# A change to a kernel

A Trainium2 kernel in raw Bass. Each change is traced through the code before it is run; then its result is given, and at the end why.

## The inputs

The reference program's inputs, by name, type and shape:

~~~text
x: float32 [64, 32, 512]
cond_128: float32 [64, 128]
fside_S_0: float32 [32]
L0_cond_W0: float32 [128, 128]
L0_cond_b0: float32 [128]
L0_cond_W1: float32 [128, 128]
L0_cond_b1: float32 [128]
L0_cond_W2: float32 [128, 8]
L0_cond_b2: float32 [8]
L0_cond_weight: float32 [8, 32, 32, 1]
L0_cond_bias_k: float32 [8, 32]
L0_attn_in_proj_w: float32 [10304, 512]
L0_attn_conv_weight: float32 [6144, 4]
L0_attn_conv_bias: float32 [6144]
L0_attn_dt_bias: float32 [64]
L0_attn_A_log: float32 [64]
L0_attn_D: float32 [64]
L0_attn_norm_weight: float32 [4096]
L0_attn_out_proj_w: float32 [512, 4096]
L0_cond2_weight: float32 [32, 8, 9]
L0_cond2_c_weight: float32 [32, 128]
L0_ffn_weight: float32 [512, 512]
L0_ffn_bias: float32 [512]
L0_ffn_centroids: float32 [64, 512]
L0_ffn_assignments: int32 [512]
~~~

## The kernel

This version passes the check below. Parts that the changes do not touch are left out, as marked.

~~~python
from contextlib import ExitStack
import concourse.bass as bass
from concourse import mybir
from concourse.alu_op_type import AluOpType as ALU
F32 = mybir.dt.float32
FR = mybir.dt.float32r
I32 = mybir.dt.int32
ACT = mybir.ActivationFunctionType
AX = mybir.AxisListType
NT = 16
NS = 32
XP = 520
RW = 3
RO = 2
C_ID, C_U, C_GM, C_WM, C_ONE, C_R, C_V, C_B4, C_T16, C_IOTA, C_END = 0, 128, 256, 384, 512, 640, 768, 800, 804, 820, 821
P_CW, P_CB, P_D, P_NW, P_B0, P_B1, P_DTB, P_AL, P_FS, P_END = 0, 192, 240, 272, 304, 305, 306, 307, 308, 309
ATANH = (0.3333333366025886, 0.19999853166420317, 0.14296178984803795, 0.10853288028800023, 0.11612164156967222)
GELU_IN = 128 + 128 + 64 + 8
class Queue:
    def __init__(self, book, step=1):
        self.items, self.book = [], book
    def wait(self, kind, key):
        self.items.append(("wait", kind, key))
    def op(self, fn, kind=None, key=None, step=1):
        if kind is not None:
            events = self.book.setdefault(kind, {})
            assert key not in events, (kind, key)
            events[key] = (len(events) + 1) * step
        self.items.append(("op", fn, kind, step))
    def emit(self, eng, sems):
        seen = {}
        for it in self.items:
            if it[0] == "wait":
                v = self.book[it[1]][it[2]]
                if seen.get(it[1], 0) < v:
                    eng.wait_ge(sems[it[1]], v)
                    seen[it[1]] = v
            else:
                ins = it[1](eng)
                if it[2] is not None:
                    ins.then_inc(sems[it[2]], it[3])
def adaln_attn_ffn_kernel(nc, x, emb, gin, b2, wbank, biask, w_in, w_dt, w_out, prm, cst, cw4, ctxw,
                          w_ffn, b_ffn, asg, x2s, out):
    ctx = ExitStack()
    with ctx:
        def sb(name, shape, dt=F32):
            return ctx.enter_context(nc.sbuf_tensor(name, shape, dt))
        acc = sb("acc", [128, NT, XP])
# ... lines 49 to 54 left out
        yh = sb("yh", [128, 2, 512], FR)
# ... lines 56 to 81 left out
        y = sb("y", [128, 2, 512])
        yq = sb("yq", [128, 512])
        yg = sb("yg", [128, 512])
        ysum = sb("ysum", [128, 256])
        yss = sb("yss", [128, 2, 128])
# ... lines 87 to 89 left out
        C = sb("C", [128, C_END])
        P = sb("P", [128, P_END])
        AW = sb("AW", [128, NT, 32])
        bd2 = sb("bd", [128, 2, 128])
        abh2 = sb("ab", [64, 2, 128], FR)
        sm = sb("sm", [64, 64])
        scol = sb("scol", [128, 1])
        gin_t = y[:, 0, 0:GELU_IN]
        w4 = sb("w4", [128, 3, 32])
        cxb = sb("cxb", [128, NT])
        s4 = sb("s4", [128, 8])
        pmx = sb("pmx", [128, 64])
        ex = sb("ex", [128, 2, 64])
        PS = ctx.enter_context(nc.psum_tensor("PS", [128, 8, 512], F32))
        PP, PT, PG, PY, PO = (0, 1, 4), 2, 3, (5, 6), (7, 7, 5, 6)
        SEG = (7, 6)
# ... lines 106 to 111 left out
        def bc(a, *shape):
            return a.to_broadcast(list(shape))
        sp.op(lambda e: e.dma_start(gin_t, gin), "ld_g", 0, 16)
        sp.op(lambda e: e.dma_start(P[:, :], prm), "ld_p", 0, 16)
# ... lines 116 to 121 left out
        for T in range(4):
            sp.op(lambda e, T=T: e.dma_start(acc[:, T, 4:516], x[T]), f"ld_x0{T}", 0, 16)
        early = RW
        for m in range(early):
            sp.op(lambda e, m=m: e.dma_start(rw[:, m, :], w_in[m]), f"ld_w{m}", (0, m), 16)
        sp.op(lambda e: e.dma_start(cb[:, 0, 0:256], w_dt), "ld_wd", 0, 16)
        sp.op(lambda e: e.dma_start(y[:, 1, 0:96], cw4), "ld_c4", 0, 16)
        sp.op(lambda e: e.dma_start(yq[:, 0:128], ctxw), "ld_cx", 0, 16)
        for c in range(1, 4):
            sp.op(lambda e, c=c: e.dma_start(acc[:, 4 * c:4 * c + 4, 4:516], x[4 * c:4 * c + 4].rearrange("t p d -> p t d")),
                  f"ld_x{c}", 0, 16)
        def load_w(u, m):
            q = 10 * u + m
            if q >= RW:
                qq = q - RW
                sp.wait("w_lo", (qq // 10, qq % 10))
                sp.wait("w_hi", (qq // 10, qq % 10))
            sp.op(lambda e: e.dma_start(rw[:, q % RW, :], w_in[(10 * (u % 8) + m)]), f"ld_w{q % RW}", (u, m), 16)
        def load_o(u, j):
            q = 4 * u + j
            if q >= RO:
                qq = q - RO
                sp.wait("o_lo", (qq // 4, qq % 4))
                sp.wait("o_hi", (qq // 4, qq % 4))
            sp.op(lambda e: e.dma_start(ro[:, q % RO, :], w_out[4 * (u % 8) + j]), f"ld_o{q % RO}", (u, j), 16)
        def split_w_hi(u, m):
            q = 10 * u + m
            act.wait(f"ld_w{q % RW}", (u, m))
            if u >= 1:
                act.wait("proj", (2 * u - 1, m))
            act.op(lambda e: e.copy(wh[:, m, :], rw[:, q % RW, :]), "w_hi", (u, m))
        def split_w_lo(u, m):
            q = 10 * u + m
            pool.wait("w_hi", (u, m))
            pool.op(lambda e: e.tensor_tensor(wl[:, m, :], rw[:, q % RW, :], f(wh[:, m, :]), ALU.subtract), "w_lo", (u, m))
        def split_o_hi(u, j):
            q, c = 4 * u + j, P_NW + 4 * (u % 8) + j
            act.wait(f"ld_o{q % RO}", (u, j))
            if u >= 1:
                act.wait("O", (2 * u - 1, 3))
            act.op(lambda e: e.mul(oh[:, j, :], ro[:, q % RO, :], P[:, c:c + 1]), "o_hi", (u, j))
        def split_o_lo(u, j):
            q, c = 4 * u + j, P_NW + 4 * (u % 8) + j
            dve.wait("o_hi", (u, j))
            dve.op(lambda e: e.scalar_tensor_tensor(out=ol[:, j, :], in0=ro[:, q % RO, :], scalar=P[:, c:c + 1],
                                                    in1=f(oh[:, j, :]), op0=ALU.mult, op1=ALU.subtract), "o_lo", (u, j))
        dve.op(lambda e: e.memset(mh[:, :], -0.5), "mh", 0)
        dve.op(lambda e: e.memset(Lt[:, 0:512], 1.0), "fill", 0)
        dve.wait("fill", 0)
        dve.op(lambda e: e.tensor_copy(yh[:, 0, :], Lt[:, 0:512]), "ones", 0)
        def keep_busy(times):
            pe.wait("ones", 0)
            for _ in range(times):
                pe.op(lambda e: e.matmul(PS[:, SEG[0], :], yh[:, 0, 0:128], yh[:, 0, :], start=True, stop=True))
        act.wait("mh", 0)
        act.op(lambda e: e.activation(s4[:, 7:8], mh[:, 0:1], ACT.Gelu), "table", 0)
        dve.op(lambda e: e.memset(acc[:, :, 0:4], 0.0), "pad", 0)
        dve.op(lambda e: e.memset(acc[:, :, 516:520], 0.0), "pad", 1)
        dve.wait("ld_c", 0)
        dve.op(lambda e: e.tensor_copy(onr, C[0:64, C_ONE:C_ONE + 128]), "uf", 0)
        dve.op(lambda e: e.tensor_copy(uf[:, :], C[:, C_U:C_U + 128]), "uf", 1)
        W0, W1, eT, W2 = gin_t[:, 0:128], gin_t[:, 128:256], gin_t[:, 256:320], gin_t[:, 320:328]
        h1, h2 = yg[:, 0:64], yg[:, 64:128]
        keep_busy(4)
        pe.wait("ld_g", 0)
        pe.op(lambda e: e.matmul(PS[:, PT, 0:64], W0, eT, start=True, stop=True), "mlp", 0)
        act.wait("mlp", 0)
        act.wait("ld_p", 0)
        act.op(lambda e: e.activation(h1, PS[:, PT, 0:64], ACT.Gelu, bias=P[:, P_B0:P_B0 + 1]), "mlpa", 0)
        keep_busy(1)
        pe.wait("mlpa", 0)
        pe.op(lambda e: e.matmul(PS[:, PG, 0:64], W1, h1, start=True, stop=True), "mlp", 1)
        act.wait("mlp", 1)
        act.op(lambda e: e.activation(h2, PS[:, PG, 0:64], ACT.Gelu, bias=P[:, P_B1:P_B1 + 1]), "mlpa", 1)
        keep_busy(1)
        pe.wait("mlpa", 1)
        pe.op(lambda e: e.matmul(PS[0:64, PT, 0:8], h2, W2, start=True, stop=True), "mlp", 2)
        dve.wait("mlp", 2)
        dve.wait("ld_b2", 0)
        lg, eb, att, nm1, sm1, rc1 = sm[:, 8:16], sm[:, 16:24], sm[:, 24:32], sm[:, 32:33], sm[:, 33:34], sm[:, 34:35]
        dve.op(lambda e: e.tensor_tensor(lg, PS[0:64, PT, 0:8], b2t, ALU.add), "sx", 0)
        dve.wait("sx", 0)
        dve.op(lambda e: e.tensor_reduce(nm1, lg, AX.X, ALU.max, negate=True), "sx", 1)
        act.wait("sx", 1)
        act.op(lambda e: e.activation(eb, lg, ACT.Exp, bias=nm1, accum_out=sm1), "sxe", 0)
        dve.wait("sxe", 0)
        dve.op(lambda e: e.reciprocal(rc1, sm1), "sx", 2)
        dve.wait("sx", 2)
        dve.op(lambda e: e.tensor_scalar(att, eb, rc1, None, ALU.mult), "sx", 3)
        dve.wait("sx", 3)
        attx = cb[0:64, 1, 0:128].rearrange("p (t k) -> p t k", t=16)
        dve.op(lambda e: e.tensor_tensor(attx, bc(att.rearrange("p (o k) -> p o k", o=1), 64, 16, 8),
                                         bc(C[0:64, C_T16:C_T16 + 16].rearrange("p (t o) -> p t o", o=1), 64, 16, 8),
                                         ALU.mult), "sx", 4)
        keep_busy(6)
        pe.wait("sx", 4)
        pe.wait("ld_bk", 0)
        pe.op(lambda e: e.matmul(PS[:, PY[0], 0:128], C[0:64, C_R:C_R + 128], cb[0:64, 1, 0:128], start=True, stop=True), "mix", 0)
        pe.op(lambda e: e.transpose(PS[0:8, PY[1], 0:64], att, C[0:64, C_ID:C_ID + 64]), "mix", 1)
        attr = big[:, 4096:4224].rearrange("p (t k) -> p t k", t=16)
        attT = pb[0:8, 64:128]
        dve.wait("mix", 0)
        dve.op(lambda e: e.tensor_copy(big[:, 4096:4224], PS[:, PY[0], 0:128]), "mx", 0)
        dve.wait("mix", 1)
        dve.op(lambda e: e.tensor_copy(attT, PS[0:8, PY[1], 0:64]), "mx", 1)
        keep_busy(1)
        pe.wait("mx", 1)
        pe.op(lambda e: e.matmul(PS[0:64, PG, 64:96], attT, bkt, start=True, stop=True), "mix", 2)
        def mixing_weights_pool(c):
            pool.wait("mx", 0)
            pool.wait("ld_wb", 0)
            tmp = big[:, 1024 * c:1024 * c + 1024].rearrange("p (t o k) -> p t o k", t=4, o=32)
            pool.op(lambda e: e.tensor_tensor(
                tmp, bc(attr[:, 4 * c:4 * c + 4, :].rearrange("p t (o k) -> p t o k", o=1), 128, 4, 32, 8),
                bc(wb.rearrange("p (u o) k -> p u o k", u=1), 128, 4, 32, 8), ALU.mult), "mxp", (c, 8))
            for k in (4, 2, 1):
                dst = tmp[:, :, :, 0:k] if k > 1 else AW[:, 4 * c:4 * c + 4, :].rearrange("p t (o k) -> p t o k", k=1)
                pool.wait("mxp", (c, 2 * k))
                pool.op(lambda e, k=k, dst=dst: e.tensor_tensor(dst, tmp[:, :, :, 0:k], tmp[:, :, :, k:2 * k], ALU.add),
                        "mxp", (c, k))
        def mixing_weights_part(T, c):
            n = c - T
            attp = PS[:, PY[0], 0:128].rearrange("p (t k) -> p t k", t=16)
            tmp = big[:, 256 * T:256 * c].rearrange("p (t o k) -> p t o k", t=n, o=32)
            dve.op(lambda e: e.tensor_tensor(
                tmp, bc(attp[:, T:c, :].rearrange("p t (o k) -> p t o k", o=1), 128, n, 32, 8),
                bc(wb.rearrange("p (u o) k -> p u o k", u=1), 128, n, 32, 8), ALU.mult), "mxt", T)
            dve.wait("mxt", T)
            dve.op(lambda e: e.tensor_reduce(AW[:, T:c, :], tmp, AX.X, ALU.add), "awt", T)
        def bias_split():
            dve.wait("mix", 2)
            dve.op(lambda e: e.tensor_copy(agbh, PS[0:64, PG, 64:96]), "mx", 2)
            dve.wait("mx", 2)
            dve.op(lambda e: e.tensor_tensor(agbl, PS[0:64, PG, 64:96], f(agbh), ALU.subtract), "mx", 3)
        def side_inputs():
            dve.wait("ld_c4", 0)
            dve.op(lambda e: e.tensor_tensor(w4[:, :, :].rearrange("p q o -> p (q o)"), y[:, 1, 0:96], C[:, C_WM:C_WM + 96],
                                             ALU.mult), "w4", 0)
            pe.wait("ld_cx", 0)
            pe.wait("mx", 0)
            pe.op(lambda e: e.matmul(PS[:, PY[0], 128:192], yq[:, 0:128], eT, start=True, stop=True), "cx", 0)
            cxt = yq[:, 128:192].rearrange("p (t b) -> p t b", b=4)
            dve.wait("cx", 0)
            dve.op(lambda e: e.tensor_tensor(cxt, PS[:, PY[0], 128:192].rearrange("p (t b) -> p t b", b=4),
                                             bc(C[:, C_B4:C_B4 + 4].rearrange("p (o b) -> p o b", o=1), 128, 16, 4), ALU.mult),
                   "cxm", 0)
            dve.wait("cxm", 0)
            dve.op(lambda e: e.tensor_reduce(yq[:, 192:208], cxt, AX.X, ALU.add), "cxm", 1)
            dve.wait("cxm", 1)
            dve.op(lambda e: e.tensor_scalar(cxb[:, :], yq[:, 192:208], P[:, P_FS:P_FS + 1], None, ALU.add), "cxm", 2)
        def dt_weights():
            act.wait("ld_wd", 0)
            act.op(lambda e: e.copy(wdh[:, :], cb[:, 0, 0:256]), "wd", 0)
            dve.wait("wd", 0)
            dve.op(lambda e: e.tensor_tensor(wdl[:, :], cb[:, 0, 0:256], f(wdh[:, :]), ALU.subtract), "wdl", 0)
        def decay_rates():
            dve.wait("ld_p", 0)
            dve.op(lambda e: e.tensor_scalar(s4[:, 0:1], P[:, P_AL:P_AL + 1], 80.0, None, ALU.min), "al", 0)
            act.wait("al", 0)
            act.op(lambda e: e.activation(s4[:, 1:2], s4[:, 0:1], ACT.Exp), "rate", 0)
            dve.wait("rate", 0)
            dve.op(lambda e: e.tensor_scalar(scol[:, :], s4[:, 1:2], -1.0, None, ALU.mult), "al", 1)
        def X_bank(T):
            return (PT, PO[0], PY[1], PP[2], PY[0], PO[0], PY[1], PY[0])[T] if T < 8 else PT
        def X_dve(T):
            bd = bd2[:, T % 2, :]
            if T >= 2:
                dve.wait("X", T - 2)
            dve.wait(*(("awt", min(T, 1)) if T < 4 else ("mxp", (T // 4, 1))))
            dve.op(lambda e: e.tensor_tensor(
                bd.rearrange("p (b o) -> p b o", b=4), bc(AW[:, T:T + 1, :], 128, 4, 32),
                bc(C[:, C_B4:C_B4 + 4].rearrange("p (b o) -> p b o", o=1), 128, 4, 32), ALU.mult), "bd", T)
            dve.wait("mx", 3)
            for b, src, kind in ((abh2, agbh, "ab"), (abl2, agbl, "abl")):
                dve.op(lambda e, b=b, src=src: e.tensor_tensor(
                    b[:, T % 2, :].rearrange("p (b o) -> p b o", b=4), bc(f(src).rearrange("p (u o) -> p u o", u=1), 64, 4, 32),
                    bc(C[0:64, C_ID + 4 * T:C_ID + 4 * T + 4].rearrange("p (b o) -> p b o", o=1), 64, 4, 32), ALU.mult), kind, T)
        def X_pe(T, free):
            bd, bank = bd2[:, T % 2, :], X_bank(T)
            pe.wait("uf", 0)
            pe.wait("bd", T)
            pe.wait("ab", T)
            pe.wait("abl", T)
            pe.wait(f"ld_x0{T}" if T < 4 else f"ld_x{T // 4}", 0)
            for w in free:
                pe.wait(*w)
            for b, first in ((abh2, True), (abl2, False)):
                pe.op(lambda e, b=b, first=first: e.matmul(PS[:, bank, :].rearrange("p (k t) -> p k t", k=4), onr,
                                                           bc(b[:, T % 2, :].rearrange("p (k t) -> p k t", k=1), 64, 4, 128),
                                                           start=first, stop=False))
            for k in range(4):
                fn = lambda e, k=k: e.matmul(PS[:, bank, 128 * k:128 * k + 128], acc[:, T, 4 + 128 * k:132 + 128 * k],
                                             bd, start=False, stop=(k == 3))
                pe.op(fn, "X", T) if k == 3 else pe.op(fn)
        def X_split(T, dst_h=None):
            a = 128 * (T % 8)
            src = PS[:, X_bank(T), :].rearrange("p (k t) -> p k t", k=4)
            act.wait("X", T)
            act.op(lambda e: e.copy(xh[:, :, a:a + 128], src), "xh", T)
            dve.wait("xh", T)
            dve.op(lambda e: e.tensor_tensor(xl[:, :, a:a + 128], src, f(xh[:, :, a:a + 128]), ALU.subtract), "xl", T)
        def D_bank(b):
            return PT if b == 0 else PY[0]
        def D_pe(b, free):
            a = 512 * (b % 2)
# ... lines 327 to 342 left out
            def step(fn):
                if count[0]:
                    dve.wait("dch", (b, count[0] - 1))
                dve.op(fn, "dch", (b, count[0]))
                count[0] += 1
# ... lines 348 to 362 left out
            def plus_max():
                dve.wait("dre", (b, 0))
                step(lambda e: e.scalar_tensor_tensor(out=dr[:, :], in0=dr[:, :], scalar=2.0, in1=d, op0=ALU.mult, op1=ALU.add))
            def last():
                dve.wait("al", 1)
                dve.wait("dch", (b, count[0] - 1))
                dve.op(lambda e: e.tensor_scalar(da[:, :], dr[:, :], scol[:, :], -120.0, ALU.mult, ALU.max), "dsp", b)
# ... lines 370 to 378 left out
        def DT_pe(b, free):
            pe.wait("dsp", b)
            for w in free:
                pe.wait(*w)
            for i, src in enumerate((dr[:, 0:128], dr[:, 128:256], da[:, 0:128], da[:, 128:256])):
                fn = lambda e, i=i, src=src: e.transpose(PS[:, SEG[0], 128 * i:128 * i + 128], src, ident)
                pe.op(fn, "DT", b) if i == 3 else pe.op(fn)
        def DT_split(b):
            a = 4 * (b % 2)
            turned = lambda t: t[:, a:a + 4, :].rearrange("p (r i) c -> p i r c", r=2)
            dt, av_ = (PS[:, SEG[0], k:k + 256].rearrange("p (i r c) -> p i r c", i=2, r=2) for k in (0, 256))
            act.wait("DT", b)
            act.op(lambda e: e.copy(turned(dtt), dt), "dtt", b)
            act.op(lambda e: e.copy(turned(ah), av_), "ah", b)
            dve.wait("ah", b)
            dve.op(lambda e: e.tensor_tensor(turned(al), av_, f(turned(ah)), ALU.subtract), "alo", b)
        shared = [("mx", 3)]
        def who(n):
            return n // 16, (n % 16) // 2, n % 2
# ... lines 398 to 419 left out
        def evac(n, m):
# ... lines 421 to 424 left out
            if m < 6:
# ... lines 426 to 429 left out
                if z == 0:
                    act.wait("mx", 1)
                    act.wait("wd", 0)
                    act.wait("mix", 2)
# ... lines 434 to 437 left out
            else:
                act.wait(*(("yg", (n - 1, 3)) if n >= 1 else ("mxp", (3, 1))))
                act.op(lambda e: e.activation(gate[:, m - 6, :], PS[:, bank, :], ACT.Silu), "ev", (n, m))
        def taps(n, m):
# ... lines 442 to 468 left out
        def xsd_op(n, j):
            half, g, tb = who(n)
            act.wait("silu", (n, 2 + j))
            act.wait(*(("y", (n - 1, 3)) if n >= 1 else ("mxp", (3, 1))))
            c = P_D + 4 * g + j
            act.op(lambda e: e.mul(xsd[:, j, :], xs[:, j, :], P[:, c:c + 1]), "xsd", (n, j))
# ... lines 475 to 487 left out
        def seg(n):
# ... lines 489 to 493 left out
            for r in range(2):
                if n >= 1:
                    pe.wait("acc", (n - 1, 1 + 2 * r))
                else:
                    pe.wait("xl", 5 + r)
# ... lines 499 to 501 left out
        def expo(n):
            for r in range(2):
                act.wait("seg", (n, r))
                if n >= 1:
                    act.wait("M", (n - 1, 3))
                act.op(lambda e, r=r: e.activation(Lt[:, 512 * r:512 * r + 512], PS[:, SEG[r], :], ACT.Exp), "L", (n, r))
# ... lines 508 to 539 left out
        def M_dve(n, i):
            r = i % 2
            if i >= 2 or n >= 1:
                dve.wait("Y", divmod(4 * n + i - 2, 4))
            dve.wait("L", (n, i // 2))
            dve.wait("Gm", (n, i))
            dve.op(lambda e: e.tensor_tensor(
                Mb[:, r], bc(Lt[:, 256 * i:256 * i + 256].rearrange("p (h o t) -> p h o t", h=8, o=1), 128, 8, 4, 32),
                bc(gmt[:, r, :].rearrange("p (o q t) -> p o q t", o=1, q=4), 128, 8, 4, 32), ALU.mult), "M", (n, i))
        def Y(n, i):
# ... lines 550 to 556 left out
            elif n >= 1:
                pe.wait("acc", (n - 1, 2))
            if i == 0 and n in block_at:
                pe.wait("dsp", block_at[n])
# ... lines 561 to 565 left out
        def y_dve(n, i):
# ... lines 567 to 570 left out
            if z == 0:
                dve.wait("cx", 0)
            if z == 1:
                dve.wait("w4", 0)
            if z >= 2:
                dve.wait("yq", divmod(z - 2, 4))
                dve.wait("yg", divmod(z - 2, 4))
            dve.op(lambda e: e.tensor_tensor(y[:, r, :].rearrange("p (j t) -> p j t", j=4),
                                             PS[:, PY[r], :].rearrange("p (j t) -> p j t", j=4),
# ... lines 580 to 583 left out
            if z >= 1:
                dve.wait("yl", divmod(z - 1, 4))
            dve.op(lambda e: e.tensor_tensor(yg[:, :].rearrange("p (j t) -> p j t", j=4),
                                             y[:, r, :].rearrange("p (j t) -> p j t", j=4),
                                             gate[:, :, a:a + 128], ALU.mult), "yg", (n, i))
        def y_act(n, i):
            z, r = 4 * n + i, i % 2
# ... lines 591 to 593 left out
            if z >= 1:
                act.wait("ys1", divmod(z - 1, 4))
            act.op(lambda e: e.activation(yq[:, :], y[:, r, :], ACT.Square), "yq", (n, i))
            act.wait("yg", (n, i))
            act.wait("seg", (n, 1))
            if z >= 2:
                act.wait("O", divmod(z - 2, 4))
            act.op(lambda e: e.copy(yh[:, r, :], yg[:, :]), "yh", (n, i))
        def y_pool(n, i):
            z, r = 4 * n + i, i % 2
            pool.wait("yq", (n, i))
            if z >= 1:
                pool.wait("ys2", divmod(z - 1, 4))
            pool.op(lambda e: e.tensor_tensor(ysum[:, :], yq[:, 0:256], yq[:, 256:512], ALU.add), "ys1", (n, i))
            pool.wait("ys1", (n, i))
            if z >= 2:
                pool.wait("S", divmod(z - 2, 4))
            pool.op(lambda e: e.tensor_tensor(yss[:, r, :], ysum[:, 0:128], ysum[:, 128:256], ALU.add), "ys2", (n, i))
            pool.wait("yh", (n, i))
            pool.op(lambda e: e.tensor_tensor(yl[:, r, :], yg[:, :], f(yh[:, r, :]), ALU.subtract), "yl", (n, i))
        def S(n, i):
            z, r = 4 * n + i, i % 2
            pe.wait("ys2", (n, i))
            pe.wait(*shared[0])
            shared[0] = ("var", (n, i))
            pe.op(lambda e: e.matmul(PS[:, PG, 256 + 128 * r:384 + 128 * r], yss[:, r, :], C[:, C_ONE:C_ONE + 128],
                                     start=True, stop=True), "S", (n, i))
        def rstd_dve(n, i):
            z, r = 4 * n + i, i % 2
            dve.wait("S", (n, i))
            if z >= 4:
                dve.wait("rs", divmod(z - 4, 4))
            dve.op(lambda e: e.tensor_scalar(vr[:, i:i + 1], PS[:, PG, 256 + 128 * r:257 + 128 * r], 1.0 / 512.0, 1e-5,
                                             ALU.mult, ALU.add), "var", (n, i))
        def rstd_pool(n, i):
            z = 4 * n + i
            pool.wait("var", (n, i))
            pool.wait("mh", 0)
            if z >= 4:
                pool.wait("acc", divmod(z - 4, 4))
            pool.op(lambda e: e.tensor_tensor(rs[:, i:i + 1], vr[:, i:i + 1], mh[:, 0:1], ALU.pow), "rs", (n, i))
        def O(n, i):
            z, r, u = 4 * n + i, i % 2, n // 2
            pe.wait("yh", (n, i))
            pe.wait("yl", (n, i))
            pe.wait("o_lo", (u, 3))
            if i == 0:
                pe.wait("L", (n, 0))
            elif i == 1:
                pe.wait("acc", (n, 0))
            else:
                pe.wait("y", (n, i))
# ... lines 646 to 648 left out
            q = 0
            for j in range(4):
                for v, w in ((yh, oh), (yh, ol), (yl, oh)):
                    fn = lambda e, j=j, v=v, w=w, q=q: e.matmul(PS[:, PO[i], :], v[:, r, 128 * j:128 * j + 128], w[:, j, :],
                                                                start=(q == 0), stop=(q == 11))
                    pe.op(fn, "O", (n, i)) if q == 11 else pe.op(fn)
                    q += 1
        def add_out(n, i):
            half, g, tb = who(n)
            T, r = 8 * half + 4 * tb + i, i % 2
            dve.wait("O", (n, i))
            dve.wait("rs", (n, i))
            dve.wait("X", T)
            if n >= 2 and g >= 1:
                dve.wait("acc", (n - 2, i))
            dve.op(lambda e: e.scalar_tensor_tensor(out=acc[:, T, 4:516], in0=PS[:, PO[i], :], scalar=rs[:, i:i + 1],
                                                    in1=acc[:, T, 4:516], op0=ALU.mult, op1=ALU.add), "acc", (n, i))
        dve.wait("ld_wb", 0)
        dve.wait("mx", 0)
        mixing_weights_part(0, 1)
        bias_split()
        X_dve(0)
        mixing_weights_part(1, 4)
        keep_busy(6)
        for T in range(4):
            if T < 3:
                X_dve(T + 1)
            X_pe(T, [("mx", 1)] if T else [("sx", 0)])
            X_split(T)
            split_w_hi(0, T)
            split_w_lo(0, T)
        mixing_weights_pool(1)
        dt_weights()
        decay_rates()
        side_inputs()
        pace0 = (0, 7, 6, 0, 0, 0, 0, 7, 6, 0)
        pace = (0, 0, 0, 0, 0, 0, 0, 7, 6, 0)
        block_at = {0: 1, 15: 2, 16: 3}
        def X_tile(T, n):
            free = [{4: ("cxm", 0), 5: ("xl", 1), 6: ("xl", 2), 7: ("xl", 4)}.get(T, ("xl", T - 1))]
            if n >= 1:
                free.append(("dtx", (n - 1, 3)))
            X_pe(T, free)
            X_split(T)
        def stage(n):
            real, prev = n < NS, n >= 1
            b = block_at.get(n)
            chain = D_chain(0) if n == 0 else []
            for m in range(10 if real else 7):
                lag = 1
                if b is not None and 0 <= m - lag <= 3:
                    X_dve(4 * b + m - lag)
                if prev:
                    when = dict(O=(1, 3, 4, 5), rstd=(2, 4, 5, 6), acc=(2, 4, 5, 6)) if real else dict(O=(1, 2, 3, 4), rstd=(2, 3, 4, 5),
                                                                                                   acc=(2, 3, 4, 5))
                    at = lambda kind: [i for i in range(4) if when[kind][i] == m]
                    for i in at("rstd"):
# ... lines 706 to 711 left out
                    if m <= 1:
                        A_dve(n - 1, m + 2)
                        M_dve(n - 1, m + 2)
                    for i in at("acc"):
                        add_out(n - 1, i)
                if real:
# ... lines 718 to 732 left out
                if real:
# ... lines 734 to 737 left out
                    if n == 0 and m < 6:
                        split_w_hi(0, m + 4)
                        split_w_lo(0, m + 4)
                    if m < 6:
# ... lines 742 to 753 left out
                    if n % 2 == 1 and n < NS - 1:
                        split_w_hi(n // 2 + 1, m)
                        split_w_lo(n // 2 + 1, m)
                if n == 0 and m in (2, 3):
# ... lines 758 to 761 left out
                if b is not None:
                    if 1 <= m - lag <= 4:
                        X_tile(4 * b + m - 1 - lag, n)
                    if m == 6:
                        D_pe(b, [("acc", (n - 1, 2))] if n >= 1 else [("xl", 7)])
                        chain.extend(D_chain(b))
                if prev:
# ... lines 769 to 788 left out
                if n == NS:
# ... lines 790 to 793 left out
                    if m >= 2:
                        second(m - 2)
        end_n = NS - 1
        def last_acc(T):
            return ("acc", (16 * (T // 8) + 14 + (T // 4) % 2, T % 4))
        def store_x2(T):
            sp.wait(*last_acc(T))
            sp.wait("pad", 1)
            sp.op(lambda e: e.dma_start(x2s[T], acc[:, T, :]), f"sx{T // 4}", T, 16)
        def G_of(T):
            w = (wh, wl)[(T % 4) // 2][:, :, :].rearrange("p a b -> p (a b)").bitcast(F32)
            return w[:, 2068 * (T % 2):2068 * (T % 2) + 2068].rearrange("p (b c) -> p b c", b=4)
        def load_G(T):
            sp.wait(f"sx{T // 4}", 4 * (T // 4) + 3)
            if T < 4:
                sp.wait("proj", (end_n, 4 if T % 2 == 0 else 8))
            else:
                sp.wait("cv", T - 4)
            for j in range(4):
                src = bass.AP(x2s.tensor, T * 128 * XP + j, [[XP, 32], [32 * XP, 4], [1, 517]])
                sp.op(lambda e, j=j, src=src: e.dma_start(G_of(T)[32 * j:32 * j + 32], src), f"ld_G{T % 4}", (T, j), 16)
        xhf = xh[:, :, :].rearrange("p a b -> p (a b)")
        xlf = xl[:, :, :].rearrange("p a b -> p (a b)")
        fh = xhf[:, 0:2304].rearrange("p (k c) -> p k c", k=4)
        fl = xlf[:, 0:2304].rearrange("p (k c) -> p k c", k=4)
        rwf = rw[:, :, :].rearrange("p a b -> p (a b)")
        rof = ro[:, :, :].rearrange("p a b -> p (a b)")
        raws = (rwf[:, 0:576], rwf[:, 576:1152], rof[:, 0:576], rwf[:, 0:576])
        bB = pb[:, :]
        asi, asf, ohf = xs[0:64, 2, :].bitcast(I32), xs[0:64, 3, :], Lt[0:64, 0:512]
        LATE = 10
        def x3_slot(high, T):
            if T < LATE:
                return (xhf if high else xlf)[:, 2304 + 512 * (T % 3):2816 + 512 * (T % 3)]
            if T < LATE + 4:
                return (oh if high else ol)[:, T - LATE, :]
            return (yh if high else yl)[:, T - LATE - 4, :]
        for u in range(16):
            if u == 0:
                for m in range(early, 10):
                    load_w(0, m)
            for j in range(4):
                load_o(u, j)
            if u < 15:
                for m in range(10):
                    load_w(u + 1, m)
            if u == 8:
                for T in range(8):
                    store_x2(T)
        sp.wait("w_lo", (15, 9))
        for k in (0, 1):
            sp.op(lambda e, k=k: e.dma_start(raws[k], w_ffn[k]), f"ld_f{k}", 0, 16)
        sp.wait("o_lo", (15, 3))
        sp.op(lambda e: e.dma_start(raws[2], w_ffn[2]), "ld_f2", 0, 16)
        load_G(0)
# ... lines 849 to 852 left out
        sp.op(lambda e: e.dma_start(raws[3], w_ffn[3]), "ld_f3", 0, 16)
        sp.wait("silu", (end_n, 5))
        sp.op(lambda e: e.dma_start(bB, b_ffn), "ld_bf", 0, 16)
        sp.wait("T", (end_n, 3))
        for j in range(4):
            sp.wait("xsd", (end_n, j))
        sp.op(lambda e: e.dma_start(asi, asg), "ld_as", 0, 16)
        for T in range(8, 12):
            store_x2(T)
        def weights2(k):
            act.wait(f"ld_f{k}", 0)
            act.wait("proj", (end_n, 9))
            act.op(lambda e: e.copy(fh[:, k, :], raws[k]), "fh", k)
            pool.wait("fh", k)
            pool.op(lambda e: e.tensor_tensor(fl[:, k, :], raws[k], f(fh[:, k, :]), ALU.subtract), "fl", k)
        def one_hot():
            dve.wait("ld_as", 0)
            dve.op(lambda e: e.tensor_copy(asf, asi), "oh0", 0)
            dve.wait("oh0", 0)
            dve.wait("M", (end_n, 3))
            dve.op(lambda e: e.tensor_scalar(ohf, asf, C[0:64, C_IOTA:C_IOTA + 1], None, ALU.is_equal), "oh1", 0)
            dve.op(lambda e: e.memset(pmx[:, :], 0.0), "pm", -1)
        spots = [big[:, 2048 + 512 * T:2560 + 512 * T] for T in range(14)] + [dtx[:, 0, :], dtx[:, 1, :]]
        qs = sb("qs", [128, NT])
        def conv2(T):
            bank = PP[T % 2]
            pe.wait(f"ld_G{T % 4}", (T, 3))
            if T >= 2:
                pe.wait("x3", T - 2)
            else:
                pe.wait("ev", (end_n, 8 + T))
            G = G_of(T)
            for q, off in enumerate((0, 4, 5)):
# ... lines 886 to 889 left out
        def x3_act(T):
            act.wait("cv", T)
            if T >= 2:
                act.wait("xt", T - 2)
            else:
                act.wait("T", (end_n, 3))
            act.op(lambda e: e.activation(xs[:, T % 2, :], PS[:, PP[T % 2], :], ACT.Identity, bias=cxb[:, T:T + 1]), "x3", T)
        def turn(T):
            pe.wait("x3", T)
            if T >= 1:
                pe.wait("x3l", T - 1)
            else:
                pe.wait("dtx", (end_n, 3))
            for k in range(4):
                fn = lambda e, k=k: e.transpose(PS[:, PT, 128 * k:128 * k + 128], xs[:, T % 2, 128 * k:128 * k + 128], ident)
                pe.op(fn, "xt", T) if k == 3 else pe.op(fn)
        def x3_split(T):
            act.wait("xt", T)
            if T >= LATE:
                act.wait("O", (end_n, 3))
            elif T >= 3:
                act.wait("ff", (T - 3, 0))
            act.op(lambda e: e.copy(x3_slot(True, T), PS[:, PT, :]), "x3h", T)
            dve.wait("x3h", T)
            dve.op(lambda e: e.tensor_tensor(x3_slot(False, T), PS[:, PT, :], f(x3_slot(True, T)), ALU.subtract), "x3l", T)
        FB = ((SEG[0], PP[2]), PY)
        def ffn_bank(T, c):
            if c == 0 and T >= LATE + 2:
                return (PP[0], PP[1], FB[0][1], FB[1][1])[T - LATE - 2]
            return FB[T % 2][c]
        def ffn(T, c):
            bank = ffn_bank(T, c)
            pe.wait("x3l", T)
            pe.wait("fl", 3)
            if c == 0 and T >= LATE + 4:
                pe.wait("dn", (T, 1))
            elif c == 0 and T >= LATE + 2:
                pe.wait("x3", T + 2)
            elif T >= 2:
                pe.wait("dn", (T - 2, c))
            else:
                pe.wait("acc", (end_n, 1) if T == 0 else (end_n, 3))
            q = 0
            for k in range(4):
                for v, w in ((True, fh), (True, fl), (False, fh)):
                    fn = lambda e, k=k, v=v, w=w, q=q: e.matmul(
                        PS[:, bank, 0:288], x3_slot(v, T)[:, 128 * k:128 * k + 128],
                        w[:, k, 288 * c:288 * c + 288], start=(q == 0), stop=(q == 11))
                    pe.op(fn, "ff", (T, c)) if q == 11 else pe.op(fn)
                    q += 1
        def dense(T, c):
            a, b = ((0, 288), (288, 512))[c]
            dve.wait("ff", (T, c))
            if T == 0:
                dve.wait("yh", (end_n, 3))
                dve.wait("Y", (end_n, 3))
            if c == 1:
                dve.wait("se", T)
            dve.op(lambda e: e.tensor_tensor(spots[T][:, a:b], PS[:, ffn_bank(T, c), 0:b - a], bB[:, a:b], ALU.add), "dn", (T, c))
        def ffn_ops(T):
            r = T % 2
            banks = FB[r]
            lgt = PS[:, banks[1], 224:288]
            nm, sx, rc = s4[:, 2 + r:3 + r], s4[:, 4 + r:5 + r], s4[:, 6 + r:7 + r]
            d = spots[T]
            dve.wait("ff", (T, 1))
            if T >= 1:
                dve.wait("fn", T - 1)
                dve.wait("q", T - 1)
            dve.op(lambda e: e.tensor_reduce(s4[:, 0:1], lgt, AX.X, ALU.max), "fm", T)
            dve.wait("fm", T)
            dve.op(lambda e: e.tensor_scalar(nm, s4[:, 0:1], -10.0, None, ALU.mult), "fn", T)
            act.wait("fn", T)
            if T >= 2:
                act.wait("pm", T - 2)
                act.wait("qm", T - 2)
            act.op(lambda e: e.activation(ex[:, r, :], lgt, ACT.Exp, bias=nm, scale=10.0, accum_out=sx), "se", T)
            dve.wait("ld_bf", 0)
            if T < LATE:
                dense(T, 0)
            dense(T, 1)
            dve.op(lambda e: e.reciprocal(rc, sx), "frc", T)
            dve.wait("frc", T)
            dve.op(lambda e: e.tensor_scalar(ex[:, r, :], ex[:, r, :], rc, None, ALU.mult), "pp", T)
            dve.wait("pp", T)
            dve.wait("pm", T - 1)
            dve.op(lambda e: e.tensor_tensor(pmx[:, :], pmx[:, :], ex[:, r, :], ALU.max), "pm", T)
            dve.op(lambda e: e.tensor_reduce(s4[:, 1:2], ex[:, r, :], AX.X, ALU.max), "qm", T)
            dve.wait("qm", T)
            dve.op(lambda e: e.tensor_scalar(qs[:, T:T + 1], s4[:, 1:2], 0.01, None, ALU.is_gt), "q", T)
            dve.wait("q", T)
            if T >= LATE:
                return
            dve.op(lambda e: e.scalar_tensor_tensor(out=d, in0=d, scalar=qs[:, T:T + 1], in1=acc[:, T, 4:516],
                                                    op0=ALU.mult, op1=ALU.add), "res", T)
        def second(step):
            if step < NT:
                conv2(step)
                x3_act(step)
            if 1 <= step <= NT:
                turn(step - 1)
                x3_split(step - 1)
            if 2 <= step <= NT + 1:
                ffn(step - 2, 1)
                if step - 2 < LATE:
                    ffn(step - 2, 0)
                ffn_ops(step - 2)
            if step == 5:
                for T in range(12, 16):
                    store_x2(T)
            if step + 4 < NT:
                load_G(step + 4)
        for n in range(NS + 1):
            stage(n)
        for step in range(5, NT + 2):
            second(step)
        for T in range(LATE, LATE + 2):
            ffn(T, 0)
        pe.wait("pm", NT - 1)
        pe.wait("x3l", NT - 1)
        pe.op(lambda e: e.transpose(PS[0:64, PT, 0:128], pmx[:, :], ident), "pt", 0)
        dve.wait("pt", 0)
        csel = gmt[0:64, 0, 0:128]
        dve.op(lambda e: e.tensor_reduce(sm[:, 40:41], PS[0:64, PT, 0:128], AX.X, ALU.max), "cs", 0)
        dve.wait("cs", 0)
        dve.op(lambda e: e.tensor_scalar(csel, bc(sm[:, 40:41], 64, 128), 0.01, None, ALU.is_gt), "cs", 1)
        ffn(LATE + 2, 0)
        pe.wait("cs", 1)
        pe.wait("oh1", 0)
        pe.wait("var", (end_n, 3))
        pe.op(lambda e: e.matmul(PS[:, PG, :], csel, ohf, start=True, stop=True), "rsel", 0)
        for T in range(LATE + 3, NT):
            ffn(T, 0)
        rsel = PS[:, PG, :]
        last_store = [0]
        def stored(T, kind):
            last_store[0] = T
            sp.wait(kind, T)
            sp.op(lambda e: e.dma_start(out[T], acc[:, T, 4:516]), "st", T, 16)
        def finish(T):
            dve.wait("rsel", 0)
            dve.wait("res", T)
            dve.wait(f"sx{T // 4}", 4 * (T // 4) + 3)
            dve.op(lambda e: e.copy_predicated(acc[:, T, 4:516], rsel.bitcast(I32), spots[T]), "fin", T)
            stored(T, "fin")
        def finish_late(T):
            d = spots[T]
            dense(T, 0)
            dve.wait("rsel", 0)
            dve.wait("dn", (T, 0))
            dve.op(lambda e: e.scalar_tensor_tensor(out=d, in0=d, scalar=qs[:, T:T + 1], in1=rsel, op0=ALU.mult, op1=ALU.mult), "sel", T)
            pool.wait("sel", T)
            pool.wait(f"sx{T // 4}", 4 * (T // 4) + 3)
            pool.op(lambda e: e.tensor_tensor(acc[:, T, 4:516], acc[:, T, 4:516], d, ALU.add), "add", T)
            stored(T, "add")
        for T in range(4):
            finish(T)
        for T in range(LATE, NT):
            finish_late(T)
            finish(T - LATE + 4)
        sp.wait("st", last_store[0])
        sems = {k: ctx.enter_context(nc.semaphore("s_" + k)) for k in book}
        block = ctx.enter_context(nc.Block())
        block.sync(lambda e: sp.emit(e, sems))
        block.tensor(lambda e: pe.emit(e, sems))
        block.scalar(lambda e: act.emit(e, sems))
        block.vector(lambda e: dve.emit(e, sems))
        block.gpsimd(lambda e: pool.emit(e, sems))
def kernel(x, cond_128, fside_S_0, L0_cond_W0, L0_cond_b0, L0_cond_W1, L0_cond_b1, L0_cond_W2, L0_cond_b2,
           L0_cond_weight, L0_cond_bias_k, L0_attn_in_proj_w, L0_attn_conv_weight, L0_attn_conv_bias, L0_attn_dt_bias,
           L0_attn_A_log, L0_attn_D, L0_attn_norm_weight, L0_attn_out_proj_w, L0_cond2_weight, L0_cond2_c_weight,
           L0_ffn_weight, L0_ffn_bias, L0_ffn_centroids, L0_ffn_assignments):
    import numpy as np
    import concourse.bacc as bacc
    from concourse.bass_utils import run_bass_kernel_spmd
    A = np.asarray
    cat = np.concatenate
    xa = A(x).reshape(16, 128, 512)
    embT = A(cond_128).T
    gin = cat([A(L0_cond_W0), A(L0_cond_W1), embT, A(L0_cond_W2)], axis=1)
    b2 = np.tile(A(L0_cond_b2)[None, :], (64, 1))
    wbank = np.tile(A(L0_cond_weight)[..., 0].transpose(2, 1, 0).reshape(32, 256), (4, 1))
    wi = A(L0_attn_in_proj_w)
    def lay(rows):
        return wi[rows].T.reshape(4, 128, 128).transpose(1, 0, 2).reshape(128, 512)
    rows = []
    for g in range(8):
        rows += [8192 + 128 * g, 9216 + 128 * g] + [4096 + 512 * g + 128 * j for j in range(4)] + [512 * g + 128 * j for j in range(4)]
    w_in = np.stack([lay(slice(r, r + 128)) for r in rows])
    w_dt = wi[10240:10304].T.reshape(4, 128, 64).transpose(1, 0, 2).reshape(128, 256)
    w_out = A(L0_attn_out_proj_w).T.reshape(32, 128, 512)
# ... lines 1081 to 1088 left out
    dtb = np.tile(A(L0_attn_dt_bias), 2)[:, None]
    alog = np.tile(A(L0_attn_A_log), 2)[:, None]
    prm = cat([cwp, cbp, Dp, nw, A(L0_cond_b0)[:, None], A(L0_cond_b1)[:, None], dtb, alog, np.tile(A(fside_S_0), 4)[:, None]], axis=1)
# ... lines 1092 to 1109 left out
    wt = np.tile(w2.transpose(1, 2, 0), (4, 1, 1))
    cw4 = np.concatenate([np.stack([wt[:, j], wt[:, 4 + j], wt[:, 8]], axis=1) for j in range(4)]).reshape(128, 96)
    ctxw = np.tile(A(L0_cond2_c_weight).T, (1, 4))
    w_ffn = cat([A(L0_ffn_weight).T, A(L0_ffn_centroids).T], axis=1).reshape(4, 128, 576)
    b_ffn = np.tile(cat([A(L0_ffn_bias), np.zeros(64, np.float32)])[None, :], (128, 1))
    asg = np.tile(A(L0_ffn_assignments)[None, :], (64, 1))
# ... lines 1116 to 1119 left out
    for name, a in arrays.items():
        a = np.ascontiguousarray(a)
        maps[f"in_{name}"] = a
        args.append(nc.dram_tensor(f"in_{name}", a.shape, mybir.dt.from_np(a.dtype), kind="ExternalInput").ap())
    o = nc.dram_tensor("out_x", (16, 128, 512), F32, kind="ExternalOutput").ap()
    x2s = nc.dram_tensor("x2s", (16, 128, XP), F32, kind="Internal").ap()
    adaln_attn_ffn_kernel(nc, *args, x2s, o)
    r = run_bass_kernel_spmd(nc, [maps], core_ids=[0])
    return r.results[0]["out_x"].reshape(64, 32, 512)
~~~

## The check

Each version is built for the chip and then run in the instruction-level simulator with its race detector on. The run must end, and the outputs must be finite and agree with the reference within bounds. A version can fail by a data race, a semaphore race, a deadlock, NaN or inf, wrong values, a read of memory that it has not written, or a refusal by the build. The simulator fills memory that was never written with NaN and refuses most reads of bytes that still belong to an earlier tile.

## Change 1, to the kernel above

~~~diff
--- before.py
+++ after.py
@@ -172,7 +172,7 @@
         def keep_busy(times):
             pe.wait("ones", 0)
             for _ in range(times):
-                pe.op(lambda e: e.matmul(PS[:, SEG[0], :], yh[:, 0, 0:128], yh[:, 0, :], start=True, stop=True))
+                pe.op(lambda e: e.matmul(PS[:, PP[0], :], yh[:, 0, 0:128], yh[:, 0, :], start=True, stop=True))
         act.wait("mh", 0)
         act.op(lambda e: e.activation(s4[:, 7:8], mh[:, 0:1], ACT.Gelu), "table", 0)
         dve.op(lambda e: e.memset(acc[:, :, 0:4], 0.0), "pad", 0)
@@ -253,13 +253,14 @@
             dve.op(lambda e: e.tensor_copy(agbh, PS[0:64, PG, 64:96]), "mx", 2)
             dve.wait("mx", 2)
             dve.op(lambda e: e.tensor_tensor(agbl, PS[0:64, PG, 64:96], f(agbh), ALU.subtract), "mx", 3)
+        def context_pe():
+            pe.wait("ld_cx", 0)
+            pe.wait("mx", 0)
+            pe.op(lambda e: e.matmul(PS[:, PY[0], 128:192], yq[:, 0:128], eT, start=True, stop=True), "cx", 0)
         def side_inputs():
             dve.wait("ld_c4", 0)
             dve.op(lambda e: e.tensor_tensor(w4[:, :, :].rearrange("p q o -> p (q o)"), y[:, 1, 0:96], C[:, C_WM:C_WM + 96],
                                              ALU.mult), "w4", 0)
-            pe.wait("ld_cx", 0)
-            pe.wait("mx", 0)
-            pe.op(lambda e: e.matmul(PS[:, PY[0], 128:192], yq[:, 0:128], eT, start=True, stop=True), "cx", 0)
             cxt = yq[:, 128:192].rearrange("p (t b) -> p t b", b=4)
             dve.wait("cx", 0)
             dve.op(lambda e: e.tensor_tensor(cxt, PS[:, PY[0], 128:192].rearrange("p (t b) -> p t b", b=4),
@@ -670,12 +671,23 @@
         X_dve(0)
         mixing_weights_part(1, 4)
         keep_busy(6)
+        X_dve(1)
         for T in range(4):
-            if T < 3:
-                X_dve(T + 1)
             X_pe(T, [("mx", 1)] if T else [("sx", 0)])
-            X_split(T)
-            split_w_hi(0, T)
+            keep_busy((4, 1, 1, 0)[T])
+            if T == 0:
+                X_split(0)
+                X_dve(2)
+                split_w_hi(0, 0)
+            if T == 1:
+                X_dve(3)
+            if T >= 1:
+                X_split(T)
+                split_w_hi(0, T)
+        context_pe()
+        keep_busy(4)
+        pool.wait("bd", 3)
+        for T in range(4):
             split_w_lo(0, T)
         mixing_weights_pool(1)
         dt_weights()
@@ -821,7 +833,7 @@
         raws = (rwf[:, 0:576], rwf[:, 576:1152], rof[:, 0:576], rwf[:, 0:576])
         bB = pb[:, :]
         asi, asf, ohf = xs[0:64, 2, :].bitcast(I32), xs[0:64, 3, :], Lt[0:64, 0:512]
-        LATE = 10
+        LATE, APART = 10, 2
         def x3_slot(high, T):
             if T < LATE:
                 return (xhf if high else xlf)[:, 2304 + 512 * (T % 3):2816 + 512 * (T % 3)]
@@ -980,6 +992,9 @@
             dve.wait("q", T)
             if T >= LATE:
                 return
+            if T < APART:
+                dve.op(lambda e: e.tensor_scalar(d, d, qs[:, T:T + 1], None, ALU.mult), "res", T)
+                return
             dve.op(lambda e: e.scalar_tensor_tensor(out=d, in0=d, scalar=qs[:, T:T + 1], in1=acc[:, T, 4:516],
                                                     op0=ALU.mult, op1=ALU.add), "res", T)
         def second(step):
@@ -1003,8 +1018,7 @@
             stage(n)
         for step in range(5, NT + 2):
             second(step)
-        for T in range(LATE, LATE + 2):
-            ffn(T, 0)
+        ffn(LATE, 0)
         pe.wait("pm", NT - 1)
         pe.wait("x3l", NT - 1)
         pe.op(lambda e: e.transpose(PS[0:64, PT, 0:128], pmx[:, :], ident), "pt", 0)
@@ -1013,12 +1027,11 @@
         dve.op(lambda e: e.tensor_reduce(sm[:, 40:41], PS[0:64, PT, 0:128], AX.X, ALU.max), "cs", 0)
         dve.wait("cs", 0)
         dve.op(lambda e: e.tensor_scalar(csel, bc(sm[:, 40:41], 64, 128), 0.01, None, ALU.is_gt), "cs", 1)
-        ffn(LATE + 2, 0)
         pe.wait("cs", 1)
         pe.wait("oh1", 0)
         pe.wait("var", (end_n, 3))
         pe.op(lambda e: e.matmul(PS[:, PG, :], csel, ohf, start=True, stop=True), "rsel", 0)
-        for T in range(LATE + 3, NT):
+        for T in range(LATE + 1, NT):
             ffn(T, 0)
         rsel = PS[:, PG, :]
         last_store = [0]
@@ -1042,11 +1055,30 @@
             pool.wait(f"sx{T // 4}", 4 * (T // 4) + 3)
             pool.op(lambda e: e.tensor_tensor(acc[:, T, 4:516], acc[:, T, 4:516], d, ALU.add), "add", T)
             stored(T, "add")
-        for T in range(4):
-            finish(T)
+        def finish_apart(T):
+            d = spots[T]
+            pool.wait("rows", 0)
+            pool.wait("res", T)
+            pool.wait(f"sx{T // 4}", 4 * (T // 4) + 3)
+            pool.op(lambda e: e.tensor_tensor(d, d, rows, ALU.mult), "sel2", T)
+            pool.wait("sel2", T)
+            pool.op(lambda e: e.tensor_tensor(acc[:, T, 4:516], acc[:, T, 4:516], d, ALU.add), "add", T)
+            stored(T, "add")
+        rows = y[:, 0, :]
+        pe.op(lambda e: e.matmul(PS[:, PT, :], csel, ohf, start=True, stop=True), "rsel2", 0)
+        act.wait("rsel2", 0)
+        act.wait("yg", (end_n, 3))
+        act.op(lambda e: e.copy(rows, PS[:, PT, :]), "rows", 0)
+        finish(2)
+        finish(3)
+        finish_apart(0)
+        finish(4)
+        finish(5)
+        finish_apart(1)
         for T in range(LATE, NT):
             finish_late(T)
-            finish(T - LATE + 4)
+            if T < LATE + 4:
+                finish(T - LATE + 6)
         sp.wait("st", last_store[0])
         sems = {k: ctx.enter_context(nc.semaphore("s_" + k)) for k in book}
         block = ctx.enter_context(nc.Block())
~~~

### Trace

1. The hunks, in order.
- H1: `keep_busy` writes bank `PP[0]` = 0 instead of `SEG[0]` = 7.
- H2: the `cx` matmul (`PS[:, PY[0], 128:192]`, bank 5) moves with its waits `ld_cx`, `("mx", 0)` into `context_pe()`.
- H3: the prologue is reordered: `X_dve(1..3)` earlier, extra `keep_busy`, `context_pe()` after the loop, `split_w_lo(0, 0..3)` behind `pool.wait("bd", 3)`.
- H4: `APART = 2`.
- H5: for T < 2, `res` becomes `d * qs` in `spots[T]`.
- H6, H7: `ffn(11, 0)` and `ffn(12, 0)` move behind `rsel`; banks from `ffn_bank`.
- H8: `finish_apart` on GpSimd (`sel2`, `add`); matmul `rsel2` into bank `PT` = 2; ScalarE copy into `rows = y[:, 0, :]`; new order of `finish`.

2. H3, order of the queues.
VectorE: mxt0, awt0, mx2, mx3, bd0, mxt1, awt1, bd1, xl0, bd2, bd3, xl1, xl2, xl3. TensorE: busy, X0, busy, X1, busy, X2, busy, X3, cx, busy.
Can it lock? `X_dve(2)` waits `("X", 0)`, and X0 needs bd0, ab0, abl0, issued earlier. `X_dve(3)` waits `("X", 1)`, which needs bd1 and `("mx", 1)`. xl1 waits xh1, which stands on ScalarE behind `w_hi (0,0)`, needing only `ld_w0`. `split_w_hi(0, 3)` needs `load_w(0, 3)`, which waits `w_lo (0,0)`. That now waits `bd 3`, which depends on X1 and on xl0, neither of which needs `w_hi (0,3)`. The chain has no cycle.
`bd2[:, T % 2]` is reused after `("X", T - 2)`, as the printed wait says.

3. H2, bank 5.
`mixing_weights_part` reads `PS[:, PY[0], 0:128]` on VectorE (mxt0, mxt1). The Trainium skill, PSUM — Partial Sum Buffer, says two engines on one bank and quadrant collide even at disjoint columns. Is cx ordered after mxt1? X_pe(1) waits `bd 1`, which followed `dve.wait("awt", 1)`, and awt1 followed `dve.wait("mxt", 1)`. TensorE has passed that wait before cx. X1 to X3 use banks 7, 6 and 4, not 5. X4 takes bank 5 and waits `("cxm", 0)`, which follows `dve.wait("cx", 0)`. Bank 5 is ordered on both sides. On the printed calls cx followed X3 on the TensorE queue before the change too.

4. H1, bank 0.
The printed `keep_busy` calls all precede `stage(0)`. Bank 0 is `PP[0]`, presumably written next by `proj`, which is left out, as is part of `stage`. The PSUM page states that matmuls start and complete in program order, so a later matmul into bank 0 lands after the dummies. Nothing printed reads bank 0 in the prologue. The move is needed: dummies after X1 would have overwritten bank 7 while xh1 and xl1 read it. The reads of `yh[:, 0, :]` are ordered before `y_act`'s write of `yh`, because `y_act` waits `("seg", (n, 1))`, a later TensorE increment, before it.

5. H5 and values.
For T = 0, 1: `d = dense * qs`, then `d * rows`, then `acc + d`. Before: `acc = d*q + acc` where `rsel` is nonzero. `csel` comes from `is_gt`, and `ohf` is a one-hot from `is_equal`, so `rsel` is 0 or 1 and both forms agree; `finish_late` uses the same product form. The new `tensor_scalar` follows `dve.wait("q", T)`, and that VectorE increment comes after `dense(T, 0)` and `dense(T, 1)` in the queue, at the position the old `res` op had. `res` keys remain T = 0..9 in order.

6. H6, H7, banks of `ffn(T, 0)`.
T = 10: `FB[0][0]` = 7, waits `dn (8, 0)`. T = 11: bank 5, waits `dn (9, 0)`; bank 5 was last used by `ffn(9, 0)`. T = 12, 13: banks 0 and 1, waiting `x3` 14 and 15. T = 14, 15: banks 4 and 6, waiting `dn (T, 1)`. All these increments are issued before the tail and need nothing from it. `ff` values are assigned in trace order 10, 11, ..., 15, which is the TensorE order. None of these touches `PG` = 3.

7. H8, `rsel2` into bank 2.
Earlier users of bank 2: `x3_split(15)` (ScalarE x3h, VectorE x3l), the `pt` transpose, and the `cs 0` reduce. TensorE has passed `pe.wait("x3l", NT - 1)` and `pe.wait("cs", 1)`, and cs1 followed `dve.wait("cs", 0)`. `oh1` was waited too. Shapes: `csel` [64, 128], `ohf` [64, 512], output [128, 512], one bank, `start=True`. ScalarE reads bank 2 after `act.wait("rsel2", 0)`, while VectorE reads bank 3 and the ffn banks; no bank is shared.

8. H8, the write of `rows = y[:, 0, :]`.
Readers of `y[:, r, :]`: the `yg` op on VectorE, covered by `act.wait("yg", (end_n, 3))`, and the Square `yq` on ScalarE itself, last for r = 0 at (31, 2). Is that same-engine read ordered? ScalarE waited `xt 15` and `rsel2` on TensorE. TensorE earlier waited `ys2 (31, 2)` in `S`, and GpSimd had waited `yq (31, 2)` before it. The chain of semaphores closes it. `y` is not among the printed tail aliases: `spots` use `big` and `dtx`, `G_of` uses `wh`, `wl`. Lines 49 to 89 are partly left out, but `y` is its own `sb` allocation.

9. H8, GpSimd in `finish_apart`.
All operands are SBUF fp32, which is legal there. `d` is read after `res T`, `rows` after `rows 0`, and the add after `pool.wait("sel2", T)`. Who last wrote `acc[:, T]`? `add_out` at `last_acc(0)` = (14, 0). `store_x2` waited for it, and the pool waits `sx0` at key 3, value 64: all four stores on that semaphore, so the DMA read of `acc` is also complete. The old `res` read of `acc` is gone for these tiles. `add` keys 0, 1, 10..15 are unique and in pool order; `sel2` is a new kind.

10. H8, coverage and deadlock.
`finish`: 2, 3, 4, 5, then T − 4 for T = 10..13, giving 6..9; apart: 0, 1; late: 10..15. All 16 tiles are stored once. `finish(T)` waits `res T`, defined for 2..9. Store order: 2, 3, 0, 4, 5, 1, 10, 6, 11, 7, 12, 8, 13, 9, 14, 15. `last_store` = 15 has value 16 × 16 = 256, the full count. `rsel2` stands behind `ffn(15, 0)`, whose waits were settled in step 6, so `rows` arrives without any tail VectorE work. The pool runs add0, add1, then waits `sel 10`; VectorE waits on nothing from the pool here. The sync queue only waits. No cycle forms.

11. Build. No new tensor is allocated. Three semaphore kinds are added: `rsel2`, `rows`, `sel2`. The Trainium skill, Trainium Kernel Development and Optimization, gives 256 per core; the total of `book` cannot be formed from the printed lines, though the printed kinds number roughly 120.

12. Weighing. No printed access is left unordered, no wait cycle appears, and the arithmetic for tiles 0 and 1 is equivalent. The riskiest new access is the ScalarE write of `y[:, 0, :]` from bank 2, closed by `act.wait("rsel2", 0)` and `act.wait("yg", (end_n, 3))` with the chain of step 8. Residual doubt lies in the semaphore total and in the omitted `stage` and `proj` lines around bank 0. The forecast is a pass.

Verdict before the run: it passes the check (chance of passing: 77 in 100).

### Result

The version passed the check.

## Why change 1 passed

A near version failed with a data race:

~~~text
PsumBankConflict: PSUM bank conflict (core 0): DVE READ(PS) and the earlier Activation READ(PS) both use PSUM bank 3, partitions 0-31, and nothing orders them: the earlier instruction is Activation instruction #1287 and engine DVE is only synchronized with Activation instructions through #1286.
Prior Instruction I-14285 : ACT TensorCopy wait:S[s_rsel]>=1 out=[dt.float32@y_set:[[1024, 128], [1, 512]]] in=[dt.float32@PS_set+1536:[[4096, 128], [1, 512]]]  update:S[s_rows]++1
[cut]
~~~

From that version to this one:

~~~diff
--- before.py
+++ after.py
@@ -1066,7 +1066,8 @@
             stored(T, "add")
         rows = y[:, 0, :]
-        act.wait("rsel", 0)
+        pe.op(lambda e: e.matmul(PS[:, PT, :], csel, ohf, start=True, stop=True), "rsel2", 0)
+        act.wait("rsel2", 0)
         act.wait("yg", (end_n, 3))
-        act.op(lambda e: e.copy(rows, rsel), "rows", 0)
+        act.op(lambda e: e.copy(rows, PS[:, PT, :]), "rows", 0)
         finish(2)
         finish(3)
~~~

The weak spot was giving GpSimd the row mask. GpSimd cannot read PSUM, so ScalarE copies the mask into `rows`, while VectorE reads `rsel = PS[:, PG, :]` (bank 3) in `finish` and `finish_late` after `dve.wait("rsel", 0)`, with no wait on `rows`.

The near version had `e.copy(rows, rsel)` behind `act.wait("rsel", 0)`. Both engines waited for the same matmul and not for each other. The message names that copy, `I-14285`, at `PS_set+1536` (3 × 512, bank 3). The VectorE reader is not named in the part of the message shown; it is likely the `copy_predicated` of `finish(2)`. In the starting kernel only VectorE read `rsel`.

The rule is in the message and in the Trainium skill, PSUM — Partial Sum Buffer, which agree: two engines on one bank and quadrant collide unless ordered, reads against reads included.

This version recomputes the mask with `matmul(PS[:, PT, :], csel, ohf, ...)` into bank 2, and ScalarE reads it after `act.wait("rsel2", 0)`. Bank 2 is free by then: TensorE has passed `pe.wait("x3l", NT - 1)` and `pe.wait("cs", 1)`, which cover its last readers. The ffn banks that VectorE reads meanwhile are 7, 5, 0, 1, 4 and 6. A chip run: not run.

The trace in hindsight. Step 7 decided it: ScalarE reads bank 2, VectorE bank 3 and the ffn banks, and the earlier readers of bank 2 were waited for. Step 12 named that copy but stressed the `y` write rather than the bank separation.

Step 10 is false in "`rows` arrives without any tail VectorE work": `rsel2` stands behind `pe.wait("cs", 1)`, so it needs two VectorE ops, `cs` 0 and 1. Both precede `finish(2)`, so no cycle forms. Step 1 is too wide in "`X_dve(1..3)` earlier": on the VectorE queue only `X_dve(3)` moves, ahead of xl1.

Step 4 guessed that `proj` writes bank 0 next; step 8 relied on the left-out call of `S`. The pass settles, for the simulator, the doubts over bank 0 and the semaphore total.

To carry over. When a change adds a second engine as reader of a PSUM result, check either that the two engines' reads of that bank and quadrant are ordered against each other, in either direction, or that it reads a different bank whose earlier readers the producing matmul has waited for. A shared wait on the producer does not order two readers.
